# First raw-Bass version of the two-layer CIN tower: embedding gathers, folded pair weights, block-diagonal triple sums and a three-layer MLP

A Trainium2 kernel in raw Bass, reviewed for correctness before it was run.

## The reference

~~~python
import numpy as np
import jax
import jax.numpy as jnp
def _softmax(x, axis=-1):
    return jax.nn.softmax(x, axis=axis)
def _gelu(x):
    return jax.nn.gelu(x, approximate=True)
def _silu(x):
    return jax.nn.silu(x)
def _sigmoid(x):
    return jax.nn.sigmoid(x)
def _layernorm(x, axis=-1, eps=1e-05):
    m = jnp.mean(x, axis=axis, keepdims=True)
    v = jnp.var(x, axis=axis, keepdims=True)
    return (x - m) / jnp.sqrt(v + eps)
def _scatter_add(tgt, idx, src, axis=0):
    return tgt.at[idx].add(src)
def _segment_sum(src, seg, n):
    return jax.ops.segment_sum(src, seg, n)
kernel_name = 'mk_dlrm_tower_d1_rec_r8_6e815f'
def setup_inputs(seed: int=0):
    np.random.seed(seed)
    _w = jnp.asarray
    def _rec_inputs():
        import jax
        import jax.numpy as jnp
        _tk = jax.random.key(seed)
        dense_ctx = jax.random.normal(jax.random.fold_in(_tk, 190), (512, 16), jnp.float32)
        ids = jnp.stack([jax.random.randint(jax.random.fold_in(_tk, 200 + f), (512,), 0, v, jnp.int32) for f, v in enumerate([125000, 125000, 1250, 1250, 1000, 125000, 125000, 1000, 125000, 12500, 12500, 125000, 125000, 1250, 1000, 1000, 1250, 1000, 12500, 1250, 1000, 1250, 12500, 12500, 12500, 12500])], axis=1)
        tbl_0 = 0.05 * jax.random.normal(jax.random.fold_in(_tk, 500 + 0), (125000, 32), jnp.float32)
        tbl_1 = 0.05 * jax.random.normal(jax.random.fold_in(_tk, 500 + 1), (125000, 32), jnp.float32)
        tbl_2 = 0.05 * jax.random.normal(jax.random.fold_in(_tk, 500 + 2), (1250, 32), jnp.float32)
        tbl_3 = 0.05 * jax.random.normal(jax.random.fold_in(_tk, 500 + 3), (1250, 32), jnp.float32)
        tbl_4 = 0.05 * jax.random.normal(jax.random.fold_in(_tk, 500 + 4), (1000, 32), jnp.float32)
        tbl_5 = 0.05 * jax.random.normal(jax.random.fold_in(_tk, 500 + 5), (125000, 32), jnp.float32)
        tbl_6 = 0.05 * jax.random.normal(jax.random.fold_in(_tk, 500 + 6), (125000, 32), jnp.float32)
        tbl_7 = 0.05 * jax.random.normal(jax.random.fold_in(_tk, 500 + 7), (1000, 32), jnp.float32)
        tbl_8 = 0.05 * jax.random.normal(jax.random.fold_in(_tk, 500 + 8), (125000, 32), jnp.float32)
        tbl_9 = 0.05 * jax.random.normal(jax.random.fold_in(_tk, 500 + 9), (12500, 32), jnp.float32)
        tbl_10 = 0.05 * jax.random.normal(jax.random.fold_in(_tk, 500 + 10), (12500, 32), jnp.float32)
        tbl_11 = 0.05 * jax.random.normal(jax.random.fold_in(_tk, 500 + 11), (125000, 32), jnp.float32)
        tbl_12 = 0.05 * jax.random.normal(jax.random.fold_in(_tk, 500 + 12), (125000, 32), jnp.float32)
        tbl_13 = 0.05 * jax.random.normal(jax.random.fold_in(_tk, 500 + 13), (1250, 32), jnp.float32)
        tbl_14 = 0.05 * jax.random.normal(jax.random.fold_in(_tk, 500 + 14), (1000, 32), jnp.float32)
        tbl_15 = 0.05 * jax.random.normal(jax.random.fold_in(_tk, 500 + 15), (1000, 32), jnp.float32)
        tbl_16 = 0.05 * jax.random.normal(jax.random.fold_in(_tk, 500 + 16), (1250, 32), jnp.float32)
        tbl_17 = 0.05 * jax.random.normal(jax.random.fold_in(_tk, 500 + 17), (1000, 32), jnp.float32)
        tbl_18 = 0.05 * jax.random.normal(jax.random.fold_in(_tk, 500 + 18), (12500, 32), jnp.float32)
        tbl_19 = 0.05 * jax.random.normal(jax.random.fold_in(_tk, 500 + 19), (1250, 32), jnp.float32)
        tbl_20 = 0.05 * jax.random.normal(jax.random.fold_in(_tk, 500 + 20), (1000, 32), jnp.float32)
        tbl_21 = 0.05 * jax.random.normal(jax.random.fold_in(_tk, 500 + 21), (1250, 32), jnp.float32)
        tbl_22 = 0.05 * jax.random.normal(jax.random.fold_in(_tk, 500 + 22), (12500, 32), jnp.float32)
        tbl_23 = 0.05 * jax.random.normal(jax.random.fold_in(_tk, 500 + 23), (12500, 32), jnp.float32)
        tbl_24 = 0.05 * jax.random.normal(jax.random.fold_in(_tk, 500 + 24), (12500, 32), jnp.float32)
        tbl_25 = 0.05 * jax.random.normal(jax.random.fold_in(_tk, 500 + 25), (12500, 32), jnp.float32)
        _rk = jax.random.fold_in(_tk, 7)
        W_top1 = 0.0606339 * jax.random.normal(jax.random.fold_in(_tk, 801), (272, 512), jnp.float32)
        W_top2 = 0.0441942 * jax.random.normal(jax.random.fold_in(_tk, 802), (512, 256), jnp.float32)
        W_top3 = 0.0625 * jax.random.normal(jax.random.fold_in(_tk, 803), (256, 1), jnp.float32)
        b_top1 = jnp.zeros((512,), jnp.float32)
        b_top2 = jnp.zeros((256,), jnp.float32)
        return (dense_ctx, ids, tbl_0, tbl_1, tbl_2, tbl_3, tbl_4, tbl_5, tbl_6, tbl_7, tbl_8, tbl_9, tbl_10, tbl_11, tbl_12, tbl_13, tbl_14, tbl_15, tbl_16, tbl_17, tbl_18, tbl_19, tbl_20, tbl_21, tbl_22, tbl_23, tbl_24, tbl_25, W_top1, b_top1, W_top2, b_top2, W_top3)
    dense_ctx, ids, tbl_0, tbl_1, tbl_2, tbl_3, tbl_4, tbl_5, tbl_6, tbl_7, tbl_8, tbl_9, tbl_10, tbl_11, tbl_12, tbl_13, tbl_14, tbl_15, tbl_16, tbl_17, tbl_18, tbl_19, tbl_20, tbl_21, tbl_22, tbl_23, tbl_24, tbl_25, W_top1, b_top1, W_top2, b_top2, W_top3 = _rec_inputs()
    def _L0_rec_setup():
        import jax, jax.numpy as jnp
        import numpy as np
        M_FIELDS = 26
        H1 = 128
        H2 = 128
        BATCH = 256
        EMB_K = 32
        def _cin_layer(x_prev, x0, W, b):
            return jnp.einsum('bik,bjk,hij->bhk', x_prev, x0, W) + b[None, :, None]
        key = jax.random.key(seed)
        k0, k1, k2, k3, k4 = jax.random.split(key, 5)
        inputs = jax.random.normal(k0, (BATCH, M_FIELDS, EMB_K), dtype=jnp.float32)
        W1 = jax.random.normal(k1, (H1, M_FIELDS, M_FIELDS), dtype=jnp.float32) * 0.05
        b1 = jax.random.normal(k2, (H1,), dtype=jnp.float32) * 0.05
        W2 = jax.random.normal(k3, (H2, H1, M_FIELDS), dtype=jnp.float32) * 0.05
        b2 = jax.random.normal(k4, (H2,), dtype=jnp.float32) * 0.05
        return {'inputs': inputs, 'W1': W1, 'b1': b1, 'W2': W2, 'b2': b2}
    _L0_rec_all = _L0_rec_setup()
    _L0_rec_in = {k: v for k, v in _L0_rec_all.items() if k in ('W1', 'b1', 'W2', 'b2')}
    del _L0_rec_all
    return {'dense_ctx': dense_ctx, 'ids': ids, 'tbl_0': tbl_0, 'tbl_1': tbl_1, 'tbl_2': tbl_2, 'tbl_3': tbl_3, 'tbl_4': tbl_4, 'tbl_5': tbl_5, 'tbl_6': tbl_6, 'tbl_7': tbl_7, 'tbl_8': tbl_8, 'tbl_9': tbl_9, 'tbl_10': tbl_10, 'tbl_11': tbl_11, 'tbl_12': tbl_12, 'tbl_13': tbl_13, 'tbl_14': tbl_14, 'tbl_15': tbl_15, 'tbl_16': tbl_16, 'tbl_17': tbl_17, 'tbl_18': tbl_18, 'tbl_19': tbl_19, 'tbl_20': tbl_20, 'tbl_21': tbl_21, 'tbl_22': tbl_22, 'tbl_23': tbl_23, 'tbl_24': tbl_24, 'tbl_25': tbl_25, 'W_top1': W_top1, 'b_top1': b_top1, 'W_top2': W_top2, 'b_top2': b_top2, 'W_top3': W_top3, 'L0_rec_W1': _L0_rec_in['W1'], 'L0_rec_b1': _L0_rec_in['b1'], 'L0_rec_W2': _L0_rec_in['W2'], 'L0_rec_b2': _L0_rec_in['b2']}
def reference(dense_ctx, ids, tbl_0, tbl_1, tbl_2, tbl_3, tbl_4, tbl_5, tbl_6, tbl_7, tbl_8, tbl_9, tbl_10, tbl_11, tbl_12, tbl_13, tbl_14, tbl_15, tbl_16, tbl_17, tbl_18, tbl_19, tbl_20, tbl_21, tbl_22, tbl_23, tbl_24, tbl_25, W_top1, b_top1, W_top2, b_top2, W_top3, L0_rec_W1, L0_rec_b1, L0_rec_W2, L0_rec_b2):
    import jax
    import jax.numpy as jnp
    def _L0_rec_ref(inputs, W1, b1, W2, b2):
        import jax, jax.numpy as jnp
        import numpy as np
        M_FIELDS = 26
        H1 = 128
        H2 = 128
        BATCH = 256
        EMB_K = 32
        def _cin_layer(x_prev, x0, W, b):
            return jnp.einsum('bik,bjk,hij->bhk', x_prev, x0, W) + b[None, :, None]
        x1 = _cin_layer(inputs, inputs, W1, b1)
        x2 = _cin_layer(x1, inputs, W2, b2)
        res = jnp.concatenate([x1, x2], axis=1)
        return jnp.sum(res, axis=-1)
    e = jnp.stack([tbl_0[ids[:, 0]], tbl_1[ids[:, 1]], tbl_2[ids[:, 2]], tbl_3[ids[:, 3]], tbl_4[ids[:, 4]], tbl_5[ids[:, 5]], tbl_6[ids[:, 6]], tbl_7[ids[:, 7]], tbl_8[ids[:, 8]], tbl_9[ids[:, 9]], tbl_10[ids[:, 10]], tbl_11[ids[:, 11]], tbl_12[ids[:, 12]], tbl_13[ids[:, 13]], tbl_14[ids[:, 14]], tbl_15[ids[:, 15]], tbl_16[ids[:, 16]], tbl_17[ids[:, 17]], tbl_18[ids[:, 18]], tbl_19[ids[:, 19]], tbl_20[ids[:, 20]], tbl_21[ids[:, 21]], tbl_22[ids[:, 22]], tbl_23[ids[:, 23]], tbl_24[ids[:, 24]], tbl_25[ids[:, 25]]], axis=1)
    z = _L0_rec_ref(e, L0_rec_W1, L0_rec_b1, L0_rec_W2, L0_rec_b2)
    z = z.reshape(z.shape[0], -1)
    h = jnp.concatenate([z, dense_ctx], axis=1)
    h = jnp.maximum(h @ W_top1 + b_top1, 0.0)
    h = jnp.maximum(h @ W_top2 + b_top2, 0.0)
    y = h @ W_top3
    return y
_drawn_inputs = setup_inputs
def setup_inputs(seed=0):
    import zlib
    import numpy as np
    out = dict(_drawn_inputs(seed))
    spreads = {'b_top1': (0.0, 2.0), 'b_top2': (0.0, 0.8)}
    factors = {'tbl_0': 8.0,
     'tbl_1': 8.0,
     'tbl_2': 8.0,
     'tbl_3': 8.0,
     'tbl_4': 8.0,
     'tbl_5': 8.0,
     'tbl_6': 8.0,
     'tbl_7': 8.0,
     'tbl_8': 8.0,
     'tbl_9': 8.0,
     'tbl_10': 8.0,
     'tbl_11': 8.0,
     'tbl_12': 8.0,
     'tbl_13': 8.0,
     'tbl_14': 8.0,
     'tbl_15': 8.0,
     'tbl_16': 8.0,
     'tbl_17': 8.0,
     'tbl_18': 8.0,
     'tbl_19': 8.0,
     'tbl_20': 8.0,
     'tbl_21': 8.0,
     'tbl_22': 8.0,
     'tbl_23': 8.0,
     'tbl_24': 8.0,
     'tbl_25': 8.0,
     'L0_rec_W1': 8.0,
     'L0_rec_W2': 4.141,
     'dense_ctx': 5.906}
    for name, (base, spread) in spreads.items():
        noise = np.random.default_rng([zlib.crc32(name.encode()), seed]).standard_normal(out[name].shape)
        drawn = base * np.exp(spread * noise) if base else spread * noise
        out[name] = jnp.asarray(drawn.astype(out[name].dtype))
    for name, factor in factors.items():
        out[name] = (out[name] * factor).astype(out[name].dtype)
    return out
~~~

## The kernel

A first version; none has passed the check yet.

The kernel collapses both CIN layers into weighted sums over k of products of two or three embeddings. It multiplies W2 into the symmetrised W1 once, then folds every weight whose field pair is not listed onto an equivalent listed pair, so that only 128 + 55 pair products and 26 single fields are needed. Each of the four batch quarters is gathered and turned by 32×32 blocks. TensorE then forms the sums against a block-diagonal copy of the embeddings, applies the folded weights and runs the MLP, with hand-placed semaphores and double buffers overlapping the five engines.

~~~python
from contextlib import ExitStack
import concourse.bass as bass
from concourse import mybir
F32 = mybir.dt.float32
I32 = mybir.dt.int32
U32 = mybir.dt.uint32
ALU = mybir.AluOpType
ACT = mybir.ActivationFunctionType
P = 128
SQ = 32
B, F, K, H = 512, 26, 32, 128
NQ = B // P
NG = P // SQ
ND, N1, N2 = 16, 512, 256
M1, M2 = N1 // P, N2 // P
CLIQUES = [(0, 7), (7, 6), (13, 1), (14, 12)]
START = [0]
for _, n in CLIQUES:
    START.append(START[-1] + n * (n + 1) // 2)
LIST1 = START[-1]
C0, C1, C2, C3 = (n for _, n in CLIQUES)
L2 = C0 + C1
NL2 = F - L2
A0 = L2 + C2
XB = LIST1
SB = XB + A0 * C3
RB = SB + C0 * (C1 + C2)
UB = RB + C1 * C2
NCOL = UB + 1
LIST2 = UB - SB
EF = 64
NS = EF + F
NP = P + NS
assert LIST1 == P and LIST2 <= EF and UB == F * (F + 1) // 2
NS1 = (F + 1) * NG
NS2 = (NL2 + 1) * NG
HALF = SQ // 2
G1, G2 = 4, 8
CB = 3
def build(nc, ids, tables, dense_t, w1, w2_t, columns, w_top1, w_top2, y):
    with ExitStack() as ctx:
        def sb(name, shape, dt=F32):
            return ctx.enter_context(nc.sbuf_tensor(name, shape, dt))
        def sem(name):
            return ctx.enter_context(nc.semaphore(name))
        idx = sb("idx", [P, NQ, F], I32)
        emb = sb("emb", [P, 2, F * K])
        emb_t = sb("emb_t", [P, 2, F, SQ])
        prod = sb("prod", [P, SQ, NP])
        diag = sb("diag", [P, SQ, F + 1, NG])
        sums1 = sb("sums1", [P, 2, F + 1, P])
        sums2 = sb("sums2", [NS, 2, NL2 + 1, P])
        cross = sb("cross", [P, CB, P])
        ident = sb("ident", [P, P])
        w1_sb = sb("w1_sb", [P, F, F])
        w2_sb = sb("w2_sb", [P, F, P])
        w1_pairs = sb("w1_pairs", [P, NCOL])
        w1_cross = sb("w1_cross", [P, CB, P])
        vmat = sb("vmat", [P, F, NCOL])
        u_pad = sb("u_pad", [P, NS])
        v1_t = sb("v1_t", [P, F, P])
        v2_t = sb("v2_t", [EF, NL2, P])
        z1w = sb("z1w", [P, 2 + CB, P])
        z2u = sb("z2u", [NS, P])
        cols_sb = sb("cols_sb", [P, 2 + M1 + 2 * M2])
        b12 = cols_sb[:, 0:2]
        bt1 = cols_sb[:, 2:2 + M1]
        bt2 = cols_sb[:, 2 + M1:2 + M1 + M2]
        wt3 = cols_sb[:, 2 + M1 + M2:]
        kbias = sb("kbias", [P, 2])
        wt1 = sb("wt1", [P, 2, N1])
        wt1_d = sb("wt1_d", [ND, N1])
        wt2 = sb("wt2", [P, M1, N2])
        dense = sb("dense", [ND, NQ, P])
        z_sb = sb("z_sb", [P, 2, P])
        h1_sb = sb("h1_sb", [P, M1, P])
        h2_sb = sb("h2_sb", [P, M2, P])
        y_sb = sb("y_sb", [1, B])
        bank = [ctx.enter_context(nc.psum_tensor(f"bank{i}", [P, 512], F32)) for i in range(8)]
        sum1_banks, sum2_banks = bank[0:4], bank[4:6]
        z_bank, mlp_bank = bank[6], bank[7]
        ids_in = sem("ids_in")
        cin_in = sem("cin_in")
        w2_in = sem("w2_in")
        mlp_in = sem("mlp_in")
        gathered = [sem(f"gathered{q}") for q in range(NQ)]
        ident_cleared = sem("ident_cleared")
        ident_made = sem("ident_made")
        cleared = sem("cleared")
        halved = sem("halved")
        pairs_built = sem("pairs_built")
        cross_built = sem("cross_built")
        v_filled = sem("v_filled")
        v_out_act = sem("v_out_act")
        v_out_dve = sem("v_out_dve")
        v_folded = sem("v_folded")
        turned_filled = sem("turned_filled")
        turned_out = sem("turned_out")
        emb_turned = sem("emb_turned")
        prod_ready = sem("prod_ready")
        diag_ready = sem("diag_ready")
        sum1_filled = sem("sum1_filled")
        sum1_out = sem("sum1_out")
        sum2_filled = sem("sum2_filled")
        sum2_out = sem("sum2_out")
        cross_ready = sem("cross_ready")
        z_filled = sem("z_filled")
        z_ready = sem("z_ready")
        h1_filled = sem("h1_filled")
        h1_ready = sem("h1_ready")
        h2_filled = sem("h2_filled")
        h2_ready = sem("h2_ready")
        y_filled = sem("y_filled")
        y_ready = sem("y_ready")
        stored = sem("stored")
        block = ctx.enter_context(nc.Block())
        turns = [(w1_pairs[:, 0:LIST1], z1w[:, 0, :]), (w1_pairs[:, SB:UB], z1w[0:LIST2, 1, :])]
        turns += [(w1_cross[:, s, :], z1w[:, 2 + s, :]) for s in range(CB)]
        turns += [(u_pad[:, :], z2u[:, :])]
        W1_TURNS = len(turns)
        turns += [(vmat[:, l, 0:LIST1], v1_t[:, l, :]) for l in range(F)]
        turns += [(vmat[:, L2 + l, SB:UB], v2_t[0:LIST2, l, :]) for l in range(NL2)]
        def half_used(q, half):
            return q * (SQ // G2) + (half + 1) * (HALF // G2)
        @block.sync
        def _(sp):
            sp.dma_start(idx[:], ids.rearrange("(q p) f -> p q f", p=P)).then_inc(ids_in, 16)
            sp.dma_start(w1_sb[:], w1).then_inc(cin_in, 16)
            sp.dma_start(cols_sb[:], columns).then_inc(cin_in, 16)
            sp.dma_start(w2_sb[:], w2_t).then_inc(w2_in, 16)
            sp.dma_start(wt1[:], w_top1[0:2 * P].rearrange("(c p) n -> p c n", p=P)).then_inc(mlp_in, 16)
            sp.dma_start(wt1_d[:], w_top1[2 * P:]).then_inc(mlp_in, 16)
            sp.dma_start(wt2[:], w_top2.rearrange("(c p) n -> p c n", p=P)).then_inc(mlp_in, 16)
            sp.dma_start(dense[:], dense_t).then_inc(mlp_in, 16)
            sp.wait_ge(y_ready, NQ)
            sp.dma_start(y.rearrange("b o -> o b"), y_sb[:]).then_inc(stored, 16)
            sp.wait_ge(stored, 16)
        @block.gpsimd
        def _(pool):
            nc.gpsimd.memset(ident[:], 0.0).then_inc(ident_cleared, 1)
            pool.wait_ge(ident_cleared, 1)
            nc.gpsimd.affine_select(out=ident[:], in_=ident[:], compare_op=ALU.not_equal, fill=1.0, base=0,
                                    pattern=[[-1, P]], channel_multiplier=1).then_inc(ident_made, 1)
            pool.wait_ge(ids_in, 16)
            for q in range(NQ):
                if q >= 2:
                    pool.wait_ge(emb_turned, q - 1)
                for f in range(F):
                    nc.gpsimd.indirect_dma_start(
                        out=emb[:, q % 2, f * K:(f + 1) * K], out_offset=None, in_=tables[f],
                        in_offset=bass.IndirectOffsetOnAxis(ap=idx[:, q, f:f + 1].bitcast(U32), axis=0),
                    ).then_inc(gathered[q], 16)
        @block.tensor
        def _(pe):
            pe.wait_ge(pairs_built, 1)
            pe.wait_ge(w2_in, 16)
            for l in range(F):
                if l >= 4:
                    pe.wait_ge(v_out_act if l % 2 == 0 else v_out_dve, (l - 4) // 2 + 1)
                nc.tensor.matmul(bank[l % 4][:, 0:NCOL], w2_sb[:, l, :], w1_pairs[:, :],
                                 start=True, stop=True).then_inc(v_filled, 1)
            pe.wait_ge(ident_made, 1)
            pe.wait_ge(cross_built, 1)
            pe.wait_ge(v_folded, 1)
            for n, (src, _) in enumerate(turns):
                if n == W1_TURNS:
                    pe.wait_ge(v_folded, 3)
                if n % 4 == 0 and n >= 16:
                    pe.wait_ge(turned_out, n // 4 - 3)
                rows = src.shape[1]
                mm = nc.tensor.transpose(bank[n // 4 % 4][0:rows, n % 4 * P:(n % 4 + 1) * P], src, ident[:])
                if n % 4 == 3 or n == len(turns) - 1:
                    mm.then_inc(turned_filled, 1)
            pe.wait_ge(turned_out, (len(turns) + 3) // 4)
            for q in range(NQ):
                for t in range(SQ):
                    if t % HALF == 0:
                        pe.wait_ge(prod_ready, 2 * q + t // HALF + 1)
                        pe.wait_ge(diag_ready, 2 * q + t // HALF + 1)
                    n1, n2 = q * (SQ // G1) + t // G1, q * (SQ // G2) + t // G2
                    if t % G1 == 0 and n1 >= 4:
                        pe.wait_ge(sum1_out, n1 - 3)
                    if t % G2 == 0 and n2 >= 2:
                        pe.wait_ge(sum2_out, n2 - 1)
                    moving = diag[:, t].rearrange("p l g -> p (l g)")
                    o1, o2 = t % G1 * NS1, t % G2 * NS2
                    mm = nc.tensor.matmul(sum1_banks[n1 % 4][:, o1:o1 + NS1], prod[:, t, 0:P], moving,
                                          start=True, stop=True)
                    if t % G1 == G1 - 1:
                        mm.then_inc(sum1_filled, 1)
                    mm = nc.tensor.matmul(sum2_banks[n2 % 2][0:NS, o2:o2 + NS2], prod[:, t, P:NP],
                                          moving[:, NG * L2:], start=True, stop=True)
                    if t % G2 == G2 - 1:
                        mm.then_inc(sum2_filled, 1)
                pe.wait_ge(sum1_out, (q + 1) * (SQ // G1))
                pe.wait_ge(sum2_out, (q + 1) * (SQ // G2))
                s = q % 2
                z2, z1 = z_bank[:, 0:P], z_bank[:, P:2 * P]
                for l in range(F):
                    nc.tensor.matmul(z2, v1_t[:, l, :], sums1[:, s, l, :], start=(l == 0), stop=False)
                for l in range(NL2):
                    nc.tensor.matmul(z2, v2_t[0:LIST2, l, :], sums2[0:LIST2, s, l, :], start=False, stop=False)
                nc.tensor.matmul(z2, z2u[:, :], sums2[:, s, NL2, :], start=False, stop=True)
                nc.tensor.matmul(z1, z1w[:, 0, :], sums1[:, s, F, :], start=True, stop=False)
                nc.tensor.matmul(z1, z1w[0:LIST2, 1, :], sums2[0:LIST2, s, NL2, :], start=False, stop=False)
                pe.wait_ge(cross_ready, q + 1)
                for c in range(CB):
                    mm = nc.tensor.matmul(z1, z1w[:, 2 + c, :], cross[:, c, :], start=False, stop=(c == CB - 1))
                mm.then_inc(z_filled, 1)
                if q == 0:
                    pe.wait_ge(mlp_in, 16 * 4)
                pe.wait_ge(z_ready, q + 1)
                if q:
                    pe.wait_ge(y_ready, q)
                for m in range(M1):
                    cols = slice(m * P, (m + 1) * P)
                    nc.tensor.matmul(mlp_bank[:, cols], wt1[:, 0, cols], z_sb[:, 0, :], start=True, stop=False)
                    nc.tensor.matmul(mlp_bank[:, cols], wt1[:, 1, cols], z_sb[:, 1, :], start=False, stop=False)
                    mm = nc.tensor.matmul(mlp_bank[:, cols], wt1_d[:, cols], dense[:, q, :], start=False, stop=True)
                mm.then_inc(h1_filled, 1)
                pe.wait_ge(h1_ready, q + 1)
                for m in range(M2):
                    for c in range(M1):
                        mm = nc.tensor.matmul(z_bank[:, (2 + m) * P:(3 + m) * P], wt2[:, c, m * P:(m + 1) * P],
                                              h1_sb[:, c, :], start=(c == 0), stop=(c == M1 - 1))
                mm.then_inc(h2_filled, 1)
                pe.wait_ge(h2_ready, q + 1)
                for c in range(M2):
                    mm = nc.tensor.matmul(mlp_bank[0:1, 0:P], wt3[:, c:c + 1], h2_sb[:, c, :],
                                          start=(c == 0), stop=(c == M2 - 1))
                mm.then_inc(y_filled, 1)
        @block.scalar
        def _(act):
            for l in range(0, F, 2):
                act.wait_ge(v_filled, l + 1)
                nc.scalar.activation(vmat[:, l, :], bank[l % 4][:, 0:NCOL], ACT.Copy).then_inc(v_out_act, 1)
            for n in range((len(turns) + 3) // 4):
                act.wait_ge(turned_filled, n + 1)
                for i, (src, dst) in enumerate(turns[4 * n:4 * n + 4]):
                    last = nc.scalar.activation(dst, bank[n % 4][0:src.shape[1], i * P:(i + 1) * P], ACT.Copy)
                last.then_inc(turned_out, 1)
            for q in range(NQ):
                act.wait_ge(emb_turned, q + 1)
                if q == 0:
                    act.wait_ge(cleared, 1)
                for half in range(2):
                    if q:
                        act.wait_ge(sum2_filled, half_used(q - 1, half))
                    ts = slice(half * HALF, (half + 1) * HALF)
                    for g in range(NG):
                        rows = slice(g * SQ, (g + 1) * SQ)
                        last = nc.scalar.activation(
                            diag[rows, ts, 0:F, g], emb_t[rows, q % 2, :, ts].rearrange("p f t -> p t f"), ACT.Copy)
                    last.then_inc(diag_ready, 1)
                for n in range(SQ // G1):
                    act.wait_ge(sum1_filled, q * (SQ // G1) + n + 1)
                    if q >= 2 and n == 0:
                        act.wait_ge(z_filled, q - 1)
                    src = sum1_banks[n % 4][:, 0:G1 * NS1].rearrange("p (t l g) -> p l t g", t=G1, g=NG)
                    dst = sums1[:, q % 2, :, n * G1 * NG:(n + 1) * G1 * NG].rearrange("p l (t g) -> p l t g", g=NG)
                    nc.scalar.activation(dst, src, ACT.Copy).then_inc(sum1_out, 1)
                    if n % 2:
                        m = n // 2
                        act.wait_ge(sum2_filled, q * (SQ // G2) + m + 1)
                        src = sum2_banks[m % 2][0:NS, 0:G2 * NS2].rearrange("p (t l g) -> p l t g", t=G2, g=NG)
                        dst = sums2[:, q % 2, :, m * G2 * NG:(m + 1) * G2 * NG].rearrange("p l (t g) -> p l t g", g=NG)
                        nc.scalar.activation(dst, src, ACT.Copy).then_inc(sum2_out, 1)
                act.wait_ge(z_filled, q + 1)
                if q == 0:
                    act.wait_ge(cin_in, 32)
                    act.wait_ge(cross_built, 1)
                nc.scalar.activation(z_sb[:, 0, :], z_bank[:, P:2 * P], ACT.Identity, bias=kbias[:, 0:1])
                nc.scalar.activation(z_sb[:, 1, :], z_bank[:, 0:P], ACT.Identity,
                                     bias=kbias[:, 1:2]).then_inc(z_ready, 1)
                if q == 0:
                    act.wait_ge(mlp_in, 16 * 4)
                act.wait_ge(h1_filled, q + 1)
                for m in range(M1):
                    last = nc.scalar.activation(h1_sb[:, m, :], mlp_bank[:, m * P:(m + 1) * P], ACT.Relu,
                                                bias=bt1[:, m:m + 1])
                last.then_inc(h1_ready, 1)
                act.wait_ge(h2_filled, q + 1)
                for m in range(M2):
                    last = nc.scalar.activation(h2_sb[:, m, :], z_bank[:, (2 + m) * P:(3 + m) * P], ACT.Relu,
                                                bias=bt2[:, m:m + 1])
                last.then_inc(h2_ready, 1)
                act.wait_ge(y_filled, q + 1)
                nc.scalar.activation(y_sb[:, q * P:(q + 1) * P].rearrange("o (g t) -> o t g", g=NG),
                                     mlp_bank[0:1, 0:P].rearrange("o (t g) -> o t g", g=NG),
                                     ACT.Copy).then_inc(y_ready, 1)
        @block.vector
        def _(dve):
            nc.vector.memset(diag[:], 0.0)
            nc.vector.memset(prod[:, :, P + LIST2:P + EF], 0.0)
            nc.vector.memset(cross[:], 0.0)
            nc.vector.memset(w1_cross[:], 0.0)
            nc.vector.memset(u_pad[:], 0.0).then_inc(cleared, 1)
            dve.wait_ge(cleared, 1)
            for g in range(NG):
                last = nc.vector.memset(diag[g * SQ:(g + 1) * SQ, :, F, g], 1.0)
            last.then_inc(cleared, 1)
            dve.wait_ge(cin_in, 32)
            eye = w1_sb[:].rearrange("p a b -> p (a b)")[:, 0:F * F:F + 1]
            nc.vector.tensor_scalar(eye, eye, 0.5, None, ALU.mult).then_inc(halved, 1)
            dve.wait_ge(halved, 1)
            for c, (f0, n) in enumerate(CLIQUES):
                for j in range(n):
                    o = START[c] + j * (j + 1) // 2
                    nc.vector.tensor_tensor(w1_pairs[:, o:o + j + 1], w1_sb[:, f0:f0 + j + 1, f0 + j],
                                            w1_sb[:, f0 + j, f0:f0 + j + 1], ALU.add)
            for o, u0, nu, v0, nv in ((XB, 0, A0, A0, C3), (SB, 0, C0, C0, C1 + C2), (RB, C0, C1, L2, C2)):
                nc.vector.tensor_tensor(
                    w1_pairs[:, o:o + nu * nv].rearrange("p (u v) -> p u v", v=nv),
                    w1_sb[:, u0:u0 + nu, v0:v0 + nv],
                    w1_sb[:, v0:v0 + nv, u0:u0 + nu].rearrange("p v u -> p u v"), ALU.add)
            nc.vector.tensor_copy(w1_pairs[:, UB:NCOL], cols_sb[:, 0:1]).then_inc(pairs_built, 1)
            nc.vector.tensor_scalar(kbias[:], b12, float(K), None, ALU.mult)
            dve.wait_ge(pairs_built, 1)
            for a in range(C3):
                last = nc.vector.tensor_copy(w1_cross[:, a % CB, a // CB * SQ:a // CB * SQ + A0],
                                             w1_pairs[:, XB + a:SB:C3])
            last.then_inc(cross_built, 1)
            for l in range(1, F, 2):
                dve.wait_ge(v_filled, l + 1)
                nc.vector.tensor_copy(vmat[:, l, :], bank[l % 4][:, 0:NCOL]).then_inc(v_out_dve, 1)
            dve.wait_ge(v_out_act, F // 2)
            dve.wait_ge(v_out_dve, F // 2)
            x = vmat[:, :, XB:SB].rearrange("p l (u a) -> p l u a", a=C3)
            s_ = vmat[:, :, SB:RB].rearrange("p l (u v) -> p l u v", v=C1 + C2)
            r = vmat[:, :, RB:UB]
            nc.vector.tensor_copy(u_pad[:, EF:NS], vmat[:, :, UB]).then_inc(v_folded, 1)
            def add(dst, term):
                return nc.vector.tensor_tensor(dst, dst, term, ALU.add)
            for second in range(2):
                for c, (f0, n) in enumerate(CLIQUES):
                    for j in range(n):
                        m = j if second else j + 1
                        if m == 0:
                            continue
                        o = START[c] + j * (j + 1) // 2
                        def term(pairs):
                            if second:
                                return pairs[:, f0:f0 + m, j, :].rearrange("p i v -> p v i")
                            return pairs[:, f0 + j, 0:m, :].rearrange("p i v -> p v i")
                        if c == 3:
                            t3 = x[:, f0:f0 + m, :, j].rearrange("p i u -> p u i") if second else x[:, f0 + j, :, 0:m]
                            add(vmat[:, 0:A0, o:o + m], t3)
                        else:
                            add(vmat[:, A0:F, o:o + m], term(x[:, :, f0:f0 + n]))
                        if c == 0:
                            add(vmat[:, C0:A0, o:o + m], term(s_))
                        if c == 1:
                            t1 = s_[:, f0:f0 + m, :, j].rearrange("p i u -> p u i") if second else s_[:, f0 + j, :, 0:m]
                            add(vmat[:, 0:C0, o:o + m], t1)
                            t2 = r[:, f0:f0 + m, j] if second else r[:, f0 + j, 0:m]
                            add(vmat[:, L2, o:o + m], t2)
                for v in range(C1 + C2):
                    dst = vmat[:, A0:F, SB + v:RB:C1 + C2]
                    if second:
                        add(dst, x[:, 0:C0, C0 + v, :].rearrange("p u a -> p a u"))
                    else:
                        add(dst, x[:, C0 + v, 0:C0, :].rearrange("p u a -> p a u"))
                dst = vmat[:, A0:F, RB:UB]
                last = add(dst, x[:, C0:L2, L2, :].rearrange("p v a -> p a v") if second
                           else x[:, L2, C0:L2, :].rearrange("p v a -> p a v"))
                dst = s_[:, L2, :, 0:C1]
                last = add(dst, r[:, 0:C0, :] if second
                           else s_[:, C0:L2, :, C1].rearrange("p v u -> p u v"))
                last.then_inc(v_folded, 1)
                if not second:
                    dve.wait_ge(v_folded, 2)
            for q in range(NQ):
                dve.wait_ge(gathered[q], 16 * F)
                if q >= 2:
                    dve.wait_ge(diag_ready, 2 * q - 2)
                et = emb_t[:, q % 2]
                nc.vector.transpose(et.rearrange("p f t -> p (f t)"), emb[:, q % 2]).then_inc(emb_turned, 1)
                dve.wait_ge(emb_turned, q + 1)
                for half in range(2):
                    if q:
                        dve.wait_ge(sum2_filled, half_used(q - 1, half))
                    ts = slice(half * HALF, (half + 1) * HALF)
                    def fields(a, n):
                        return et[:, a:a + n, ts].rearrange("p f t -> p t f")
                    for c, (f0, n) in enumerate(CLIQUES):
                        for j in range(n):
                            o = START[c] + j * (j + 1) // 2
                            nc.vector.tensor_tensor(prod[:, ts, o:o + j + 1], fields(f0, j + 1),
                                                    fields(f0 + j, 1).to_broadcast([P, HALF, j + 1]), ALU.mult)
                    o = P
                    for v in range(C0):
                        nv = C1 + C2
                        nc.vector.tensor_tensor(prod[:, ts, o:o + nv], fields(C0, nv),
                                                fields(v, 1).to_broadcast([P, HALF, nv]), ALU.mult)
                        o += nv
                    nc.vector.tensor_tensor(prod[:, ts, o:o + C1], fields(C0, C1),
                                            fields(L2, 1).to_broadcast([P, HALF, C1]), ALU.mult)
                    nc.vector.tensor_copy(prod[:, ts, P + EF:NP], fields(0, F)).then_inc(prod_ready, 1)
                dve.wait_ge(sum2_out, (q + 1) * (SQ // G2))
                if q:
                    dve.wait_ge(z_filled, q)
                for g in range(NG):
                    a = A0 - L2 + CB * g
                    last = nc.vector.tensor_copy(cross[g * SQ:g * SQ + A0, :, :],
                                                 sums2[EF:EF + A0, q % 2, a:a + CB, :])
                last.then_inc(cross_ready, 1)
def kernel(**inputs):
    import numpy as np
    import concourse.bacc as bacc
    from concourse.bass_utils import run_bass_kernel_spmd as run
    nc = bacc.Bacc("TRN2", target_bir_lowering=False, num_devices=1)
    arrays = {}
    def give(name, a):
        a = np.ascontiguousarray(a)
        arrays["in_" + name] = a
        return nc.dram_tensor("in_" + name, a.shape, mybir.dt.from_np(a.dtype), kind="ExternalInput").ap()
    ids = give("ids", inputs["ids"])
    tables = [give(f"tbl_{f}", inputs[f"tbl_{f}"]) for f in range(F)]
    dense_t = give("dense_t", np.asarray(inputs["dense_ctx"]).reshape(NQ, NG, SQ, ND).transpose(3, 0, 2, 1)
                   .reshape(ND, NQ, P))
    w1 = give("w1", inputs["L0_rec_W1"])
    w2_t = give("w2_t", np.asarray(inputs["L0_rec_W2"]).transpose(1, 2, 0))
    vectors = [np.asarray(inputs[n]).reshape(-1, P) for n in ("L0_rec_b1", "L0_rec_b2", "b_top1", "b_top2", "W_top3")]
    columns = give("columns", np.concatenate(vectors).T)
    y = nc.dram_tensor("out_y", (B, 1), F32, kind="ExternalOutput").ap()
    build(nc, ids, tables, dense_t, w1, w2_t, columns, give("W_top1", inputs["W_top1"]),
          give("W_top2", inputs["W_top2"]), y)
    r = run(nc, [arrays], core_ids=[0])
    return r.results[0]["out_y"]
~~~

## The check

The check is the build for the chip, then a run in the instruction-level simulator with its race detector on. The run must end, and the outputs must be finite and agree with the reference within bounds. The ways it can end:

A. it passes
B. a data race: two accesses to the same memory (SBUF, PSUM or DRAM) that nothing orders, a PSUM bank conflict among them
C. a semaphore race: a wait that different increments can meet, or an increment or clear that is not ordered with a wait and can change what the wait sees
D. deadlock or hang: instructions wait on each other for ever, whether the build finds the cycle, the simulator stops, or the run times out
E. NaN or inf turns up in an output or on the way
F. wrong values: finite, but they differ from the reference by more than the check allows
G. a read of memory that was never written or still holds another tile's data, or an access out of bounds
H. the build refuses the kernel: no space, an operand or instruction that the hardware rules do not allow, or a check of the builder such as low-precision accumulation
I. the chip stops the program with an error

## The review, before the run

**Space.** The SBUF tensors add up to about 196,900 bytes per partition; the largest are `vmat` 36,608, `prod` 27,904 and `sums1` 27,648. The Trainium skill's "SBUF — State Buffer" page gives about 208 KiB usable, so they fit. PSUM is exactly eight 2 KiB banks. The 352-column output and the bank fills of 4·108 = 432 and 8·56 = 448 columns are all within 512.

**Weight phase.** `bank[l % 4]` is reused after `(l - 4) // 2 + 1` evacuations by the engine of that parity, which is the exact count. Turns begin after `v_folded >= 1`, which follows 13 + 13 evacuations. There are 45 turns in 12 groups. The wait `turned_out, n // 4 - 3` frees the group four back, and the last group of one still increments.

**Fold.** Sources are the XB columns, never written, and list-2 columns at l ≤ 12. Destinations are list-1 columns and list-2 columns at l ≥ 13. Inside one pass no element is written twice: `SB + v:RB:C1 + C2` interleaves but stays disjoint. The passes are separated by `dve.wait_ge(v_folded, 2)`. The algebra closes:
- A×D pairs with l in A go to A pairs in both orders, for the same clique, C0×(C1+C2) and C1×C2.
- With l in D they go to clique 3.
- C0×C1×{13} collects both other forms at l = 13.
- Diagonals are added once, because the second pass uses m = j.

**Same-engine hazards on VectorE.** The skill's "VectorE: DVE Perf Modes" page says the pipeline drain does not make a same-engine read-after-write safe. The dependent steps have waits: `cleared`, `halved`, `pairs_built`, `v_out_dve`, `v_folded` and `emb_turned`. `kbias` has no increment of its own, but ACT waits for the later `cross_built`.

**Quarter loop, buffers.**
- `emb`: Pool waits `emb_turned, q - 1`, so quarter q-2 has been turned.
- `emb_t`: `diag_ready, 2 * q - 2` covers both ACT halves of q-2.
- `prod`, `diag`: `half_used(q - 1, half)` gives 4(q-1)+2 or 4q. The counted matmul is the last reader of that half.
- `sums1`, `sums2`: rewritten after `z_filled, q - 1`. That also follows VectorE's cross copy, since PE waited for `cross_ready`.
- `cross`: rewritten after `z_filled, q`.
- `z_sb`, `h1_sb`, `h2_sb`: each rewrite follows the next stage's filled semaphore from the previous quarter.

**Banks.** The sum1 reuse wait is n1-3 over four banks; the sum2 wait is n2-1 over two. `z_bank` and `mlp_bank` alternate with ACT through `z_ready`, `h1_ready`, `h2_ready` and `y_ready`. Accumulation groups sharing a bank are closed before the next `start=True`. By the "PSUM — Partial Sum Buffer" page a start clears bits and not data, so finished columns survive.

**Semaphores and progress.** `gathered[q]` reaches 26·16 = 416 before its only wait. `cin_in` (32) and `mlp_in` (64) are waited at their full totals. ACT fills both `diag` halves before evacuating, and those waits concern quarter q-1, already complete. No cycle was found.

**Layouts.** The block turn gives partition g·32+k and column f·32+t, so sums land at t·4+g. `dense_t` and the final `o (g t) -> o t g` use the same order. `cross[g*32+u, c]` matches `w1_cross[:, c, g*32+u]` with a = 3g+c; the source offset 1 + 3g skips field 13.

**Uninitialised reads.** The `prod` gap 183..191, `cross`, `w1_cross`, `u_pad` and `diag` are cleared, and the ones column is set. Matmuls on 55, 90 and 16 rows name only written rows.

**Operand rules and numerics.** Partition starts are 0, 32, 64 or 96 with legal heights. Two-input VectorE operations start both inputs at partition 0, and every pattern has at most three free dims. Everything is fp32.

**Least trust.** The long unsynchronised run of strided `add` calls into `vmat` comes first, because it needs the race detector to see interleaved columns as disjoint. The fp32 `nc.vector.transpose` over [128, 832] is next.

A 0.64, B 0.09, C 0.03, D 0.04, E 0.01, F 0.06, G 0.03, H 0.09, I 0.01

Forecast: A.

## The result

The version passed the check.

## Why

The pass settles the outcome. No run with a part left out is shown, so what follows is read from the code, and each slip below is not run.

**Gathers.** Pool issues quarters 0 and 1 without waiting for any turn, so 52 gathers can be in flight. `gathered[q]` gives each quarter its own semaphore, and `dve.wait_ge(gathered[q], 16 * F)` waits for all 416 counts. With one shared semaphore, quarter 1's increments could fill quarter 0's count. `pool.wait_ge(emb_turned, q - 1)` protects the reused half of `emb`. At q = 2 a threshold one lower would be 0, and Pool could overwrite quarter 0 while VectorE is still folding weights.

**Triple-sum banks.** `pe.wait_ge(sum2_out, n2 - 1)` is exact for two banks: group 2 waits for one evacuation. A threshold of n2 - 2 would let TensorE write `bank[4]` while ScalarE could still be reading it. This wait also covers the four sum1 banks. ScalarE evacuates sum1 groups 2m and 2m + 1 before sum2 group m, so n2 - 1 sum2 evacuations imply 2·n2 - 2 sum1 evacuations. That is at least `n1 - 3` for both sum1 groups in the span.

**`prod`, `diag` and the sums across quarters.** VectorE ends each quarter with `dve.wait_ge(sum2_out, (q + 1) * (SQ // G2))`. ScalarE ends each with waits on `z_filled`, `h1_filled`, `h2_filled` and `y_filled`. The `half_used` thresholds, 4(q-1)+2 and 4q, are therefore met before they are tested, and so is ScalarE's `z_filled, q - 1`.

**Weight fold.** Within a pass, sources are the XB columns and list-2 columns at l up to 12. Destinations are list-1 columns and list-2 columns at l from 13 up. No `add` reads what its own pass wrote. The second pass adds to the same elements again, the (j, j) columns aside, and `dve.wait_ge(v_folded, 2)` separates the passes. TensorE transposes `vmat` only after `v_folded` reaches 3. In pass two `m = j if second else j + 1` keeps the pair (j, j) from being added twice; j + 1 there would give finite wrong values.

**Zero gap.** List 2 fills `prod` columns 128 to 182 and the single fields start at 192. The memset of `prod[:, :, P + LIST2:P + EF]` covers 183 to 191. The matmul with `z2u[:, :]` contracts all 90 rows of `sums2`. Its weights there are zero, but omitting the memset would still have left TensorE reading memory that was never written.

**Cross terms.** `a = A0 - L2 + CB * g` starts at 1 + 3g and skips field 13. That matches `w1_cross`, where D-field 3g + c sits in slot c at column g·32. Without `A0 - L2` every D weight would meet the field before its own.

**`z_bank`.** The z2 group ends with `stop=True` before z1's first `start=True`. A start clears the written bits of the whole bank for the quadrants it writes. Had z1 started inside z2's chain, z2's next matmul would have overwritten its partial sum.

The result does not show the error margin. It does not show which waits the race detector needed, nor whether it would follow the implied chains if the redundant waits were removed.

## On a chip

No run on a chip is shown. Several orders depend on one VectorE or ScalarE increment standing for earlier instructions of the same engine: the last memset's `cleared`, the last `add`'s `v_folded`, and `cross_built` for `kbias`. The code shows that dependence, and nothing shown settles it on the chip, nor speed or numerical margin there.

## The review in hindsight

The forecast was right. What decided it was counting thresholds with real numbers at each reuse and tracing the fold's sources and destinations until no `add` read its own pass's output. Following the layout from the 32×32 turn to "sums land at t·4+g" also closed one possible source of wrong values.

One thing was left out. Under `emb_t`, `prod`, `diag`, `sums1` and `sums2` the review credits `half_used`, `diag_ready, 2 * q - 2` and `z_filled, q - 1` as the guards. Each is already implied: VectorE cannot begin quarter q before `sum2_out` reaches 4q, and ScalarE has waited for `z_filled` to reach q. The four-bank sum1 wait is implied by the sum2 wait in the same way. The conclusion stands, but the review did not separate the waits that carry the order from those that only repeat it.

Its place of least trust, the strided `add` calls, was reasonable. Its own source and destination check had already found no overlap; how the race detector would treat the interleaved columns was left to the run.

## What to carry to other kernels

In a hand-synchronised kernel, evaluate each reuse wait at the first trip where it can bind, and check whether an earlier wait on the same engine already implies it. Give overlapping batches of DMAs a semaphore each and wait for the full count. Where a matmul contracts over a padded row range, check that every pad row is written, because a zero weight does not excuse a read of memory that was never written. When several accumulation groups share a PSUM bank, check that each is finished before the next start.
